# A change to a kernel

A Trainium2 kernel in raw Bass. Each change is traced through the code before it is run; then its result is given, and at the end why.

## The inputs

From the reference program:

~~~python
kernel_name = 'mk_sandwich_d1_jaxref_r4_667b44'
~~~

The reference program's inputs, by name, type and shape:

~~~text
L0_attn_x: float32 [2, 2048, 256]
L0_attn_Wq: float32 [1024, 256]
L0_attn_Wk: float32 [1024, 256]
L0_attn_Wv: float32 [1024, 256]
L0_attn_Wa: float32 [1024, 256]
L0_attn_ba: float32 [1024]
L0_attn_Wb: float32 [16, 256]
L0_attn_bb: float32 [16]
L0_attn_Wg: float32 [16, 256]
L0_attn_bg: float32 [16]
L0_attn_WaR: float32 [1024, 256]
L0_attn_baR: float32 [1024]
L0_attn_Wo: float32 [256, 1024]
L0_attn_ln_w: float32 [256]
L0_attn_ln_b: float32 [256]
L0_ffn_router_w: float32 [64, 256]
L0_ffn_e_bias: float32 [64]
L0_ffn_Wg: float32 [64, 256, 128]
L0_ffn_Wu: float32 [64, 256, 128]
L0_ffn_Wd: float32 [64, 128, 256]
L0_ffn_SWg: float32 [256, 256]
L0_ffn_SWu: float32 [256, 256]
L0_ffn_SWd: float32 [256, 256]
~~~

## The kernel

This version passes the check below. Parts that the changes do not touch are left out, as marked.

~~~python
import collections
from contextlib import ExitStack
import concourse.bass as bass
from concourse import mybir
ALU = mybir.AluOpType
ACT = mybir.ActivationFunctionType
F32 = mybir.dt.float32
AX_X = mybir.AxisListType.X
P = 128
C = 64
NB = 6
NW = 2
Q = 32
EPS = 1e-5
K_TINY = 1e-24
STREAMS = [(0, 0), (0, 1), (1, 0), (1, 1)]
# ... lines 17 to 33 left out
def order_of_jobs(n, chunks):
    front, route = n + 1 < chunks, n >= 1
    def two(kind):
        return [(kind, "0"), (kind, "1")]
    ends = [("A", f"{g}{h}") for g, h in STREAMS] * front
# ... lines 39 to 46 left out
class Order:
    def __init__(self, chunks):
        self.chunks = chunks
        self.engine, self.emptied, self.done, self.before = {}, {}, {}, {}
# ... lines 51 to 57 left out
                self.engine[n, name] = ("" if table is SMALL else "front_", table[kind])
                self.done[n, name] = (p, signalled)
                self.before[n, name] = (mine[p - banks][0], mine[p - banks][2]) if p >= banks else None
                self.emptied[n, name] = seen[table[kind]]
    def bank(self, t, n, name):
        p = self.done[n, name][0]
        return t.ps[p % NB] if self.engine[n, name][0] == "" else t.ps[NB + p % NW]
    def base(self, name, n):
        front, routed, ahead = min(n, self.chunks - 1), max(n - 1, 0), min(n, self.chunks - 2)
        return {"res_ready": ahead, "xhat_ready": ahead, "ln_var_ready": 2 * n + 2 * ahead, "plus_made": front,
                "queries_made": front, "coef_ready": 4 * front, "sel_ready": routed}[name]
def blank_before(n):
    return min(40 * n, TILES) if n < 2 else min(64 + 8 * n, TILES)
def wait_blank(eng, t, n):
    stored = sum(blank_before(m + 1) - blank_before(m) for m in range(n % 3, n + 1, 3))
    eng.wait_ge(t.sem[f"blank{n % 3}_stored"], 16 * stored)
def need(eng, t, name, value):
    if value > 0:
        eng.wait_ge(t.sem[name], value)
def wait_done(eng, t, o, n, name):
    eng.wait_ge(t.sem["front_mm" if o.engine[n, name][0] else "mm_done"], o.done[n, name][1])
def wait_emptied(eng, t, o, n, name):
    front, engine = o.engine[n, name]
    if engine == "out":
        eng.wait_ge(t.sem["out_emptied"], o.emptied[n, name])
    else:
        eng.wait_ge(t.sem["front_" + engine if front else engine + "_emptied"], o.emptied[n, name])
class Tensors:
    pass
def semaphores(nc, ctx, names):
    sems = {n: ctx.enter_context(nc.semaphore(n)) for n in names}
    return sems, [sems[n] for n in names]
def alloc_shared(nc, ctx):
    t = Tensors()
    def sb(name, shape, dtype=F32):
        return ctx.enter_context(nc.sbuf_tensor(name, shape, dtype))
    t.ident = sb("ident", [P, P])
    t.ps = [ctx.enter_context(nc.psum_tensor(f"bank{i}", [P, 512], F32)) for i in range(8)]
    names = ["consts_loaded", "x_loaded", "x_res_loaded",
             "mm_done", "front_mm", "dve_emptied", "act_emptied", "out_emptied", "front_dve", "front_act",
# ... lines 98 to 104 stand in the diff
             "sh_sig_ready", "sh_h_ready", "tab_stored", "tab_loaded", "tab_ready", "blank0_stored", "blank1_stored", "blank2_stored",
             "w_loaded", "xT_done", "gu_done", "hT_done", "y_done", "xT_ready", "sig_ready", "h_ready", "hT_ready", "y_ready",
             "sig_link", "h_link", "added0", "added1",
             "sums_loaded", "fin_sum", "fin_var", "fin_guess", "fin_rows", "fin_added"]
    names += [f"scattered{k}" for k in range(TOP)]
    names += [f"row_loaded{i}" for i in range(X_RING)] + [f"out_stored{i}" for i in range(4)]
    t.sem, t.sems = semaphores(nc, ctx, names)
    return t
def alloc_tail(nc, ctx, t):
    def sb(name, shape, dtype=F32):
        return ctx.enter_context(nc.sbuf_tensor(name, shape, dtype))
    t.tiny = sb("tiny", [P, 3])
    t.x_res, t.y = sb("x_res", [P, 256]), sb("y", [P, 256])
    t.xrow = [sb(f"xrow{i}", [P, ROW]) for i in range(2)]
    t.stats, t.mv, t.ln_tmp = sb("stats", [P, 4, 6]), sb("mv", [P, 4, 2]), sb("ln_tmp", [P, 4, 2])
    t.xfs = sb("xfs", [P, 2, P])
    t.shared = sb("shared", [P, 6 * 256])
    t.shg, t.shu, t.shd = (t.shared[:, 512 * i:512 * i + 512].rearrange("p (k n) -> p k n", n=256) for i in range(3))
    t.sh_sig, t.sh_h, t.sh_y = sb("sh_sig", [P, 2 * P]), sb("sh_h", [P, 2 * P]), sb("sh_y", [P, 256])
    t.squares = sb("squares", [P, 3 * P])
    t.upper, t.ones_sq = t.squares[:, 0:P], t.squares[:, P:2 * P]
    t.rw = t.squares[:, 2 * P:3 * P].rearrange("p (k n) -> p k n", n=E)
    t.route = sb("route", [P, 15 * E])
    (t.sel, t.sel_sum, t.place, t.score, t.sfc, t.work, t.page_at, t.room, t.page_top, t.total, t.rank, t.fresh,
     t.shift, pages0, pages1) = (t.route[:, E * i:E * i + E] for i in range(15))
    t.pages = [pages0, pages1]
    t.place8, t.place8_i = sb("place8", [P, TOP]), sb("place8_i", [P, TOP], I32)
    t.groups = sb("groups", [P, 160])
    t.e_bias, t.top = t.groups[:, 0:E], t.groups[:, E:2 * E].rearrange("p (g n) -> p g n", n=8)
    t.gsum, t.gtop, t.grep, t.gmask = (t.groups[:, 128 + 8 * i:136 + 8 * i] for i in range(4))
    t.row_id, t.wsum = sb("row_id", [P, 1]), sb("wsum", [P, 2])
    t.seen = sb("seen", [P, 6 * E])
    t.page_seen = t.seen[:, 0:3 * E].rearrange("p (k n) -> p k n", n=E)
    t.tile_of, t.page_order = sb("tile_of", [P, 3]), sb("page_order", [P, 3])
    t.order_i, t.tab_i = sb("order_i", [P, 3], I32), sb("tab_i", [P, 3], I32)
def alloc_attention(nc, ctx, t):
    def sb(name, shape):
        return ctx.enter_context(nc.sbuf_tensor(name, shape, F32))
    t.wq, t.wk, t.wa, t.war = (sb(n, [P, 2, 1024]) for n in ("wq", "wk", "wa", "war"))
    t.wv = sb("wv", [P, 2, 2, 512])
# ... lines 145 to 156 left out
    t.S, t.R = sb("S", [P, 16, C]), sb("R", [P, 16, C])
# ... lines 158 to 163 left out
    t.dec = t.z[:].rearrange("p g (u n) -> p g u n", n=C)
    t.dec_end = [sb(f"dec_end{i}", [P, 2, 16]) for i in range(2)]
# ... lines 166 to 169 left out
    t.pq = sb("pq", [P, 2, 16, C])
    t.rqplus = sb("rqplus", [P, 16, C])
    t.V, t.KRt = sb("V", [P, 16, C]), sb("KRt", [P, 16, C])
    t.bgz = sb("bgz", [P, 2, 16])
    t.beta = [sb(f"beta{i}", [P, 2, 16]) for i in range(2)]
    t.L = [sb("L_s", [P, 16, C]), sb("L_r", [P, 16, C])]
    t.T, t.N, t.Z = (sb(n, [P, 32, Q]) for n in ("T", "N", "Z"))
    t.D = t.T
    t.tri, t.step = sb("tri", [P, Q, Q]), sb("step", [P, 256])
    t.inv = [sb("inv_s", [P, 16, C]), sb("inv_r", [P, 16, C])]
# ... lines 180 to 204 left out
def bc(ap, n):
    p, u = ap.shape
    return ap.rearrange("p (u o) -> p u o", o=1).broadcast_to([p, u, n])
# ... lines 208 to 224 left out
def route_groups(nc, t, link):
    link(nc.vector.max(t.gtop[:], t.gsum[:]))
    link(nc.vector.memset(t.gtop[:, 4:8], BIG))
    link(nc.vector.match_replace(out=t.grep[:], in_to_replace=t.gtop[:], in_values=t.gsum[:], imm_value=-BIG))
    link(nc.vector.tensor_scalar(t.gmask[:], t.grep[:], -BIG, None, ALU.is_equal))
    link(nc.vector.tensor_tensor(t.sfc[:].rearrange("p (g e) -> p g e", e=8),
                                 t.sfc[:].rearrange("p (g e) -> p g e", e=8), bc(t.gmask[:], 8), ALU.mult))
def route_best(nc, t, link):
    link(nc.vector.max(t.gtop[:], t.sfc[:]))
    link(nc.vector.match_replace(out=t.work[:], in_to_replace=t.gtop[:], in_values=t.sfc[:], imm_value=-BIG))
# ... lines 235 to 241 left out
def route_pages(nc, t, link, ps, n):
    before, after = t.pages[(n + 1) % 2], t.pages[n % 2]
# ... lines 244 to 248 left out
    link(nc.vector.scalar_tensor_tensor(out=t.shift[:], in0=after[:], scalar=float(P), in1=t.page_top[:],
                                        op0=ALU.mult, op1=ALU.subtract))
# ... lines 251 to 256 left out
    link(nc.vector.scalar_tensor_tensor(out=t.place[:], in0=t.place[:], scalar=1.0, in1=t.sel[:],
                                        op0=ALU.add, op1=ALU.mult))
# ... lines 259 to 263 left out
        ins = nc.vector.scalar_tensor_tensor(out=t.page_seen[:, i, :], in0=t.pages[n % 2][:], scalar=t.tile_of[:, i:i + 1],
                                             in1=t.page_seen[:, i, :], op0=ALU.is_le, op1=ALU.add)
# ... lines 266 to 286 left out
    for w, at in ((t.shg, 0), (t.shu, 256)):
# ... lines 288 to 296 left out
    return mm
def rank_matmuls(nc, t, ps):
    nc.tensor.matmul(ps[:, 0:E], t.upper[:, :], t.sel[:], start=True, stop=True)
    return nc.tensor.matmul(ps[:, E:2 * E], t.ones_sq[:, :], t.sel_sum[:], start=True, stop=True)
def invert_diagonal(nc, t, link):
    link(nc.vector.memset(t.tri[:].rearrange("p c i -> p (c i)")[:, 0:Q * Q:Q + 1], 1.0))
def invert_steps(nc, t, link, begin, end):
    s = t.tri
    for k in range(begin, end):
        rest = Q - 1 - k
        if k == 1:
            link(nc.vector.scalar_tensor_tensor(out=s[:, 0, 2:Q], in0=s[:, 1, 2:Q], scalar=s[:, 0, 1:2], in1=s[:, 0, 2:Q],
                                                op0=ALU.mult, op1=ALU.add))
        elif k == Q - 2:
            link(nc.vector.scalar_tensor_tensor(out=s[:, 0:k, Q - 1], in0=s[:, 0:k, k], scalar=s[:, k, Q - 1:Q],
                                                in1=s[:, 0:k, Q - 1], op0=ALU.mult, op1=ALU.add))
        else:
            step = t.step[:, 0:k * rest].rearrange("p (c i) -> p c i", i=rest)
            link(nc.vector.tensor_tensor(step, s[:, 0:k, k:k + 1].broadcast_to([P, k, rest]), over(s[:, k, k + 1:Q], k), ALU.mult))
            link(nc.vector.tensor_tensor(s[:, 0:k, k + 1:Q], s[:, 0:k, k + 1:Q], step, ALU.add))
def norm_matmul(nc, t, ps, i):
    squares = t.tri[:].rearrange("p c i -> p (c i)")
    for m in range(2):
        mm = nc.tensor.matmul(ps[:, 256 * m:256 * m + 256], t.ones_pair[:, :],
                              squares[:, 512 * i + 256 * m:512 * i + 256 * m + 256], start=True, stop=True)
    return mm
def key_norms(nc, t, link, sums):
    link(nc.scalar.activation(sums, sums, ACT.Ln, bias=t.tiny[:, 1:2]))
    nc.scalar.activation(sums, sums, ACT.Exp, scale=-0.5).then_inc(t.sem["norm_ready"], 1)
def gate_matmuls(nc, t, ps):
    for b in range(2):
        for j in range(2):
            r = slice(C * (j ^ b), C * (j ^ b) + C)
            dst = ps[r, b:32 + b:2]
            for kt in range(2):
                nc.tensor.matmul(dst, t.xnT[:, kt, C * b:C * b + C], t.wbg[:, kt, j, :], start=(kt == 0), stop=False)
            at = C * (j ^ b)
            mm = nc.tensor.matmul(dst, t.ones_pair[at:at + 1, at:at + C],
                                  t.bg_bias[at:at + 1, :, :].rearrange("p g u -> p (g u)")[:, b:32:2],
                                  start=False, stop=True)
# ... lines 337 to 344 stand in the diff
def attention(nc, t, chunks, X, d):
    o = Order(chunks)
    with nc.Block() as block:
        half = [slice(8 * h, 8 * h + 8) for h in range(2)]
        def flags(n):
            return n + 1 < chunks, n >= 1, n + 2 < chunks
        @block.sync
        def _(sp):
            def blank_pages(n, begin, end):
                for i in range(begin, end):
                    sp.dma_start(d.table[P * i + 1:P * i + P + 1, :], t.blank[:, :]).then_inc(
                        t.sem[f"blank{n % 3}_stored"], 16)
            for n in range(chunks):
                front, route, ahead = flags(n)
                first = blank_before(n)
                sp.dma_start(d.acc1[P * n:P * n + P, :], t.blank[:, 0:256]).then_inc(t.sem["zero_stored"], 16)
                blank_pages(n, first, (3 * first + blank_before(n + 1)) // 4)
                if ahead:
                    need(sp, t, "res_ready", o.base("res_ready", n))
                    for b in range(2):
                        sp.dma_start(t.x_new[C * b:C * b + C, :], X(n + 2, b)).then_inc(t.sem["x_loaded"], 16)
                sp.wait_ge(t.sem["x2_made"], n + 1)
                for b in range(2):
                    sp.dma_start(d.x2(n, b), t.y[C * b:C * b + C, :]).then_inc(t.sem["x2_stored"], 16)
                for b in range(2):
                    sp.dma_start(t.x_res[C * b:C * b + C, :], X(n, b)).then_inc(t.sem["x_res_loaded"], 16)
                blank_pages(n, (3 * first + blank_before(n + 1)) // 4, (first + blank_before(n + 1)) // 2)
                sp.wait_ge(t.sem["N_ready"], n + 1)
                blank_pages(n, (first + blank_before(n + 1)) // 2, blank_before(n + 1))
                sp.wait_ge(t.sem["sh_ready"], n + 1)
                for b in range(2):
                    sp.dma_start(d.acc(n, b), t.sh_y[C * b:C * b + C, :]).then_inc(t.sem["sh_stored"], 16)
            sp.dma_start(d.acc1[P * chunks:P * chunks + P, :], t.blank[:, 0:256]).then_inc(t.sem["zero_stored"], 16)
            sp.wait_ge(t.sem["x_loaded"], 32 * (chunks - 2))
            for n in range(chunks - 3, chunks):
                wait_blank(sp, t, n)
            sp.wait_ge(t.sem["zero_stored"], 16 * (chunks + 1))
            sp.wait_ge(t.sem["x_res_loaded"], 32 * chunks)
            sp.wait_ge(t.sem["x2_stored"], 32 * chunks)
            sp.wait_ge(t.sem["sh_stored"], 32 * chunks)
        @block.tensor
        def _(pe):
# ... lines 387 to 390 left out
            def four(banks, unit, pairs, first=True, last=True, whole=False):
                for i in range(8):
                    for m, (lhsT, rhs) in enumerate(pairs):
# ... lines 394 to 396 left out
                        for s in range(2):
                            u = unit(i, s)
                            for j in range(2):
                                r, to = slice(C * j, C * j + C), slice(C * (j ^ s), C * (j ^ s) + C)
# ... lines 401 to 413 left out
            def products(ps, h, pairs):
                for i, u in enumerate(range(8 * h, 8 * h + 8)):
                    for m, (lhsT, rhs) in enumerate(pairs):
                        for j in range(2):
                            r = slice(C * j, C * j + C)
# ... lines 419 to 433 left out
            def triangles(n):
                need(pe, t, "plus_made", o.base("plus_made", n + 1))
                for g in range(2):
                    crossed(n, f"A{g}", [(of(t.kplus[g]), of(t.kminus[g]))])
            def values(n):
                for h in range(2):
                    ps = begin(n, f"V{h}")
                    for b in range(2):
                        for kt in range(2):
                            for j in range(2):
                                r = slice(C * (j ^ b), C * (j ^ b) + C)
# ... lines 445 to 451 left out
            for n in range(chunks):
                front, route, ahead = flags(n)
                if front:
                    ps = begin(n, "XT")
                    need(pe, t, "xhat_ready", o.base("xhat_ready", n))
# ... lines 457 to 477 left out
                need(pe, t, "queries_made", o.base("queries_made", n))
                for i in range(4):
                    ps = begin(n, f"PQ{i}")
                    for m in range(4):
                        u = 4 * i + m
                        for j in range(2):
                            r = slice(C * j, C * j + C)
                            mm = nc.tensor.matmul(ps[r, 2 * C * m:2 * C * m + 2 * C], t.kminus[0][r, u, :],
                                                  t.pq[r, :, u, :], start=True, stop=True)
# ... lines 487 to 495 left out
                for h in range(2):
                    units(n, f"RQ{h}", h, [(of(t.kminus[1]), of(t.rqplus))])
# ... lines 498 to 502 left out
                        projection(n, f"q{i}", t.wq, i)
                ps = begin(n, "SG")
                shared_up(nc, t, ps).then_inc(t.sem["front_mm"], 1)
                pe.wait_ge(t.sem["N_ready"], n + 1)
                for g in range(2):
                    ps = begin(n, f"Z{g}")
                    for u in range(16):
                        for j in range(2):
                            top, low = slice(C * j, C * j + Q), slice(C * j + Q, C * j + C)
                            mm = nc.tensor.matmul(ps[top, Q * u:Q * u + Q], t.L[g][low, u, 0:Q], t.N[low, 16 * g + u, :],
                                                  start=True, stop=True)
                    mm.then_inc(t.sem["mm_done"], 1)
                pe.wait_ge(t.sem["T_ready"], n + 1)
                for g in range(2):
                    wait_emptied(pe, t, o, n, f"Z{g}")
                    ps = begin(n, f"X{g}")
                    for u in range(16):
                        for j in range(2):
                            top = slice(C * j, C * j + Q)
                            mm = nc.tensor.matmul(ps[top, Q * u:Q * u + Q], t.T[top, 16 * g + u, :],
                                                  t.Z[top, 16 * g + u, :], start=True, stop=True)
                    mm.then_inc(t.sem["mm_done"], 1)
                pe.wait_ge(t.sem["B_ready"], n + 1)
                wait_emptied(pe, t, o, n, "X0")
                pe.wait_ge(t.sem["inv_s_ready"], n + 1)
                crossed(n, "U", [(of(t.inv[0]), of(t.B))])
                wait_emptied(pe, t, o, n, "U1")
                crossed(n, "PR", [(lambda r, u: t.pq[r, 0, u, :], of(t.S)),
                                  (lambda r, u: t.pqT[r, u, 0, :], of(t.U))])
                for h in range(2):
                    units(n, f"SU{h}", h, [(of(t.kT[0]), of(t.U))])
                if front:
                    pe.wait_ge(t.sem["keys_squared"], n + 1)
                    for i in range(2):
                        ps = begin(n, f"NS{i}")
                        norm_matmul(nc, t, ps, i).then_inc(t.sem["front_mm"], 1)
                O = [begin(n, "O0"), begin(n, "O1")]
                ins = four(O, pair_unit, [(of(t.S), lambda r, u: t.pq[r, 1, u, :]), (of(t.R), of(t.rqplus)),
                                          (of(t.U), lambda r, u: t.pqT[r, u, 1, :])], last=False, whole=True)
                ins[1].then_inc(t.sem["O_begun"], 1)
# ... lines 543 to 549 stand in the diff
                wait_emptied(pe, t, o, n, "W1")
                for ins in four(O, pair_unit, [(of(t.B), of(t.rqT))], first=False, whole=True):
                    ins.then_inc(t.sem["O_done"], 1)
                for h in range(2):
                    units(n, f"RU{h}", h, [(of(t.kT[1]), of(t.B))])
                if front:
                    triangles(n)
                if route:
                    ps = begin(n, "RK")
                    pe.wait_ge(t.sem["sel_ready"], o.base("sel_ready", n + 1))
                    rank_matmuls(nc, t, ps).then_inc(t.sem["front_mm"], 1)
                ps = begin(n, "OUT")
                for h in range(2):
                    wait_emptied(pe, t, o, n, f"O{h}")
                for hp in range(8):
                    both = t.V[:, 2 * hp:2 * hp + 2, :].rearrange("p b n -> p (b n)")
                    mm = nc.tensor.matmul(ps[:, 0:256], both, t.wo[:, hp, :], start=(hp == 0), stop=(hp == 7))
                mm.then_inc(t.sem["mm_done"], 1)
                if front:
                    values(n)
        @block.vector
        def _(dve):
            links = [0]
            def link(ins):
                links[0] += 1
                ins.then_inc(t.sem["dve_link"], 1)
                dve.wait_ge(t.sem["dve_link"], links[0])
            def mm(n, name):
                wait_done(dve, t, o, n, name)
                return o.bank(t, n, name)
            def ln_stats(i, src):
                link(nc.vector.bn_stats(t.stats[:, i, :], src))
                nc.vector.bn_aggr(t.mv[:, i, :], t.stats[:, i, :]).then_inc(t.sem["ln_var_ready"], 1)
            def ln_apply(i, order, dst, src):
                dve.wait_ge(t.sem["ln_guess_ready"], order)
                dve.wait_ge(t.sem["ln_var_ready"], order)
                return nc.vector.tensor_scalar(dst, src, t.mv[:, i, 0:1], t.ln_tmp[:, i, 1:2],
                                               ALU.subtract, ALU.mult)
            def masked(n):
                dve.wait_ge(t.sem["coef_ready"], o.base("coef_ready", n + 1))
                for g, h in STREAMS:
                    ps = mm(n, f"A{g}{h}")
                    nc.vector.tensor_tensor(even_odd(t.L[g], h), blk(ps[:, :]), even_odd(t.L[g], h),
                                            ALU.mult).then_inc(t.sem["dve_emptied"], 1)
# ... lines 594 to 598 left out
            for n in range(chunks):
                front, route, ahead = flags(n)
                norms = o.base("ln_var_ready", n)
# ... lines 602 to 620 left out
                for h in range(2):
                    ps = mm(n, f"KS{h}")
                    nc.vector.tensor_tensor(even_odd(t.B, h), even_odd(t.V, h), blk(ps[:, :]),
                                            ALU.subtract).then_inc(t.sem["dve_emptied"], 1)
                wait_emptied(dve, t, o, n, "KS1")
                nc.vector.tensor_tensor(t.B[:], t.B[:], bc(t.beta[n % 2][:, 0, :], C), ALU.mult).then_inc(t.sem["B_ready"], 1)
# ... lines 627 to 632 left out
                for i in range(4):
                    ps = mm(n, f"PQ{i}")
                    nc.vector.tensor_tensor(t.pqT[:, 4 * i:4 * i + 4, :, :].rearrange("p u g n -> p u (g n)"),
                                            ps[:, :].rearrange("p (u n) -> p u n", n=2 * C),
                                            over(t.pq_mask[:].rearrange("p g n -> p (g n)"), 4),
                                            ALU.mult).then_inc(t.sem["dve_emptied"], 1)
                if front:
                    wait_emptied(dve, t, o, n, "BG")
                    beta = t.beta[(n + 1) % 2]
                    link(nc.vector.tensor_scalar(beta[:], t.bgz[:], 1.0, None, ALU.add))
                    nc.vector.reciprocal(beta[:], beta[:]).then_inc(t.sem["beta_ready"], 1)
                invert_steps(nc, t, link, 15, 20)
                if ahead:
                    wait_done(dve, t, o, n, "XT")
                    ln_apply(1, norms + 4, t.xhat[:, :], t.res[(n + 2) % 3][:, :]).then_inc(t.sem["xhat_ready"], 1)
                for h in range(2):
                    ps = mm(n, f"RQ{h}")
                    nc.vector.tensor_tensor(t.rqT[:, half[h], :], blk(ps[:, :]), over(t.pq_mask[:, 1, :], 8),
                                            ALU.mult).then_inc(t.sem["dve_emptied"], 1)
                invert_steps(nc, t, link, 20, Q - 1)
                nc.vector.transpose(t.N[:].rearrange("p n i -> p i n"),
                                    t.tri[:].rearrange("p c i -> p i c")).then_inc(t.sem["N_ready"], 1)
                nc.vector.transpose(t.T[:].rearrange("p n c -> p c n"), t.tri[:]).then_inc(t.sem["T_ready"], 1)
                if front:
                    wait_done(dve, t, o, n, "KT11")
                    running_sum(n, 0)
                    running_sum(n, 1)
                dve.wait_ge(t.sem["sh_sig_ready"], n + 1)
                shared_hidden_on_vector(nc, t, link, mm(n, "SG")).then_inc(t.sem["front_dve"], 1)
                if route:
                    wait_emptied(dve, t, o, n, "RL")
                    route_scores(nc, t, link)
                    route_groups(nc, t, link)
                    route_best(nc, t, link)
                for h in range(2):
                    r, rest = even_odd(t.BR, h), even_odd(t.KRt, h)
                    ps = mm(n, f"PR{h}")
                    nc.vector.tensor_tensor(r, even_odd(t.V, h), blk(ps[:, :]),
                                            ALU.subtract).then_inc(t.sem["dve_emptied"], 1)
# ... lines 672 to 679 stand in the diff
                if front:
                    keys = t.k[:].rearrange("p u n -> p (u n)")
                    dve.wait_ge(t.sem["norm_ready"], n + 1)
                    link(nc.vector.tensor_tensor(keys, keys, t.tri[:].rearrange("p c i -> p (c i)"), ALU.mult))
                    dve.wait_ge(t.sem["dec_ready"], 2 * n + 2)
                    c2 = t.c[:].rearrange("p g u n -> p g (u n)")
                    nc.vector.tensor_tensor(c2, over(keys, 2), c2, ALU.mult)
                    nc.vector.tensor_tensor(t.kplus_both[:], over(keys, 2), t.z[:], ALU.mult).then_inc(t.sem["plus_made"], 1)
                    nc.vector.tensor_tensor(t.pq[:, 0, :, 1:C], t.k[:, :, 1:C], t.dec[:, 0, :, 0:C - 1], ALU.mult)
                    nc.vector.tensor_copy(t.pq[:, 0, :, 0:1], t.k[:, :, 0:1])
                dve.wait_ge(t.sem["O_begun"], n + 1)
                for h in range(2):
# ... lines 692 to 702 stand in the diff
                                            ALU.add).then_inc(t.sem["dve_emptied"], 1)
                if front:
                    masked(n)
                if route:
                    route_pages(nc, t, link, mm(n, "RK"), n)
                    dve.sem_inc(t.sem["front_dve"], 1)
                ps = mm(n, "OUT")
                dve.wait_ge(t.sem["x2_stored"], 32 * n + 32)
                nc.vector.tensor_tensor(t.y[:], ps[:, 0:256], t.res[n % 3][:], ALU.add).then_inc(t.sem["dve_emptied"], 1)
                if route:
                    if n >= 2:
                        wait_scattered(dve, t, n - 1)
                    route_record(nc, t, link, t.xrow[n % 2])
                    count_pages(nc, t, n)
                wait_emptied(dve, t, o, n, "OUT")
        @block.scalar
        def _(act):
            links = [0]
            def link(ins):
                links[0] += 1
                ins.then_inc(t.sem["act_link"], 1)
                act.wait_ge(t.sem["act_link"], links[0])
            def mm(n, name):
                wait_done(act, t, o, n, name)
                return o.bank(t, n, name)
            def empty(n, name, dst):
                ps = mm(n, name)
                nc.scalar.copy(dst, blk(ps[:, :])).then_inc(t.sem["act_emptied"], 1)
            def front_copy(n, name, dst):
                ps = mm(n, name)
                nc.scalar.copy(dst, blk(ps[:, :])).then_inc(t.sem["front_act"], 1)
            def ln_guess(i, order):
                act.wait_ge(t.sem["ln_var_ready"], order)
                link(nc.scalar.activation(t.ln_tmp[:, i, 0:1], t.mv[:, i, 1:2], ACT.Ln, bias=t.tiny[:, 2:3]))
                nc.scalar.activation(t.ln_tmp[:, i, 1:2], t.ln_tmp[:, i, 0:1], ACT.Exp,
                                     scale=-0.5).then_inc(t.sem["ln_guess_ready"], 1)
            def diagonal(n, g):
                wait_emptied(act, t, o, n, f"A{g}1")
                for q in (0, 2):
                    r = slice(Q * q, Q * q + Q)
                    ins = nc.scalar.copy(t.D[r, 16 * g:16 * g + 16, :], t.L[g][r, :, 0:Q])
# ... lines 744 to 755 left out
            def decays(n, gate):
                act.wait_ge(t.sem["scan_done"], 2 * n + gate + 1)
                link(nc.scalar.activation(t.dec[:, gate, :, :], t.c[:, gate, :, :], ACT.Exp, scale=-1.0))
                nc.scalar.activation(t.c[:, gate, :, :], t.c[:, gate, :, :], ACT.Exp).then_inc(t.sem["dec_ready"], 1)
# ... lines 760 to 762 left out
            def decay_state(n, g, state):
                for h in range(2):
                    wait_emptied(act, t, o, n, f"{'SR'[g]}U{h}")
                    for u in range(8 * h, 8 * h + 8):
                        ins = nc.scalar.activation(state[:, u, :], state[:, u, :], ACT.Copy,
                                                   scale=t.dec_end[n % 2][:, g, u:u + 1])
# ... lines 769 to 772 left out
            for n in range(chunks):
                front, route, ahead = flags(n)
                norms = o.base("ln_var_ready", n)
                need(act, t, "queries_made", o.base("queries_made", n))
# ... lines 777 to 790 left out
                if front:
                    exp_gate(n, 1)
                    need(act, t, "beta_ready", n)
# ... lines 794 to 808 left out
                if front:
                    front_copy(n, "q0", t.q[:, half[0], :])
                    front_copy(n, "q1", t.q[:, half[1], :])
# ... lines 812 to 814 left out
                act.wait_ge(t.sem["N_ready"], n + 1)
                def inverse_diagonal(q):
                    r = slice(Q * q, Q * q + Q)
                    return nc.scalar.copy(t.inv[0][r, :, Q * (q % 2):Q * (q % 2) + Q], t.N[r, 0:16, :])
                inverse_diagonal(0)
                inverse_diagonal(1)
                for g in range(2):
                    ps = mm(n, f"Z{g}")
                    for j in range(2):
                        r = slice(C * j, C * j + Q)
                        ins = nc.scalar.copy(t.Z[r, 16 * g:16 * g + 16, :], ps[r, :].rearrange("p (u n) -> p u n", n=Q))
                    ins.then_inc(t.sem["act_emptied"], 1)
                inverse_diagonal(2)
                inverse_diagonal(3).then_inc(t.sem["inv_s_ready"], 1)
                for g in range(2):
                    ps = mm(n, f"X{g}")
                    for j in range(2):
                        r = slice(C * j, C * j + Q)
                        ins = nc.scalar.copy(t.inv[g][r, :, Q:2 * Q], ps[r, :].rearrange("p (u n) -> p u n", n=Q))
                    ins.then_inc(t.sem["act_emptied"], 1)
                if front:
                    tri = t.tri[:].rearrange("p c i -> p (c i)")
                    act.wait_ge(t.sem["T_ready"], n + 1)
# ... lines 838 to 855 left out
                act.sem_inc(t.sem["sh_ready"], 1)
                for h in range(2):
                    empty(n, f"W{h}", even_odd(t.B, h))
                for h in range(2):
                    act.wait_ge(t.sem["O_done"], 2 * n + h + 1)
                    nc.scalar.copy(by_pair(t.V[:], h), o.bank(t, n, f"O{h}")[:, :].rearrange("p (a b n) -> p a b n", b=2, n=C)).then_inc(t.sem["out_emptied"], 1)
                decay_state(n, 0, t.S)
                if front:
                    diagonal(n, 0)
                    diagonal(n, 1)
                decay_state(n, 1, t.R)
                if front:
                    empty_values(n)
        @block.gpsimd
        def _(pool):
            def diagonal(n):
                for g in range(2):
                    wait_emptied(pool, t, o, n, f"A{g}1")
                    for q in (1, 3):
                        r = slice(Q * q, Q * q + Q)
                        ins = nc.gpsimd.tensor_copy(t.D[r, 16 * g:16 * g + 16, :], t.L[g][r, :, Q:2 * Q])
                    ins.then_inc(t.sem["pool_diag"], 1)
                pool.wait_ge(t.sem["pool_diag"], 2 * n + 4)
            diagonal(-1)
            for n in range(chunks):
                front, route, ahead = flags(n)
                if n >= 2:
                    pool.wait_ge(t.sem["rec_ready"], n - 1)
                    for m in range(max(n - 1, 0) if n > 2 else 0, n):
                        wait_blank(pool, t, m)
                    scatter_row(nc, t, d.table, t.xrow[(n - 1) % 2], 0)
                    scatter_row(nc, t, d.table, t.xrow[(n - 1) % 2], 1)
                    pool.wait_ge(t.sem["x2_made"], n + 1)
                    scatter_row(nc, t, d.table, t.xrow[(n - 1) % 2], 2)
                    pool.wait_ge(t.sem["xf_ready"], n + 1)
                    scatter_row(nc, t, d.table, t.xrow[(n - 1) % 2], 3)
                    pool.wait_ge(t.sem["B_ready"], n + 1)
                    scatter_row(nc, t, d.table, t.xrow[(n - 1) % 2], 4)
                    wait_scattered(pool, t, n - 1, range(5))
# ... lines 895 to 916 stand in the diff
        half = [slice(8 * h, 8 * h + 8) for h in range(2)]
        @block.sync
        def _(sp):
            for b in range(2):
                sp.dma_start(t.x_new[C * b:C * b + C, :], X(0, b)).then_inc(t.sem["x_loaded"], 16)
            for b in range(2):
                sp.dma_start(t.xrow[1][C * b:C * b + C, 0:256], X(1, b)).then_inc(t.sem["x_res_loaded"], 16)
            for dst, src in consts:
                sp.dma_start(dst, src).then_inc(t.sem["consts_loaded"], 16)
            for dst, src in late:
                sp.dma_start(dst, src).then_inc(t.sem["late_loaded"], 16)
            sp.wait_ge(t.sem["x_res_loaded"], 32)
            sp.wait_ge(t.sem["consts_loaded"], 16 * len(consts))
            sp.wait_ge(t.sem["late_loaded"], 16 * len(late))
        @block.gpsimd
        def _(pool):
            nc.gpsimd.memset(t.tiny[:, 0:1], -K_TINY)
            nc.gpsimd.memset(t.tiny[:, 1:2], K_TINY)
            nc.gpsimd.memset(t.tiny[:, 2:3], EPS).then_inc(t.sem["tiny_ready"], 1)
            nc.gpsimd.memset(t.restart[:], 1.0).then_inc(t.sem["pool_link"], 1)
            pool.wait_ge(t.sem["pool_link"], 1)
            nc.gpsimd.memset(t.restart[:].rearrange("p (u n) -> p u n", n=C)[:, :, 0:1], 0.0).then_inc(
                t.sem["restart_ready"], 1)
            nc.gpsimd.memset(t.S[:], 0.0)
            nc.gpsimd.memset(t.page_at[:], 0.0)
            nc.gpsimd.memset(t.room[:], 0.0)
            nc.gpsimd.memset(t.page_top[:], float(P))
            nc.gpsimd.memset(t.pages[0][:], 0.0)
            nc.gpsimd.memset(t.pages[1][:], 0.0)
            nc.gpsimd.memset(t.page_seen[:], 0.0)
            nc.gpsimd.memset(t.sel_sum[:], 0.0)
            nc.gpsimd.memset(t.ones_sq[:], 1.0)
            nc.gpsimd.memset(t.R[:], 0.0)
            nc.gpsimd.memset(t.y[:], 0.0)
            nc.gpsimd.memset(t.x_res[:], 0.0)
            nc.gpsimd.memset(t.inv[0][:], 0.0)
            nc.gpsimd.memset(t.inv[1][:], 0.0)
            pool.wait_ge(t.sem["front_act"], 2)
            nc.gpsimd.tensor_tensor(t.tri[:].rearrange("p c i -> p (c i)"), t.k[:].rearrange("p u n -> p (u n)"),
# ... lines 956 to 962 stand in the diff
                nc.gpsimd.tensor_tensor(t.kminus[g][:], t.k[:], t.c[:, g, :, :], ALU.mult)
                nc.gpsimd.tensor_tensor(t.kplus[g][:], t.k[:], t.dec[:, g, :, :], ALU.mult)
            nc.gpsimd.tensor_copy(t.pq[:, 0, :, 0:1], t.k[:, :, 0:1])
            nc.gpsimd.tensor_tensor(t.pq[:, 0, :, 1:C], t.k[:, :, 1:C], t.dec[:, 0, :, 0:C - 1], ALU.mult)
            pool.wait_ge(t.sem["front_act"], 3)
            nc.gpsimd.tensor_tensor(t.pq[:, 1, :, :], t.q[:], t.dec[:, 0, :, :], ALU.mult)
            nc.gpsimd.tensor_tensor(t.rqplus[:], t.q[:], t.dec[:, 1, :, :], ALU.mult)
        @block.vector
        def _(dve):
            links = [0]
            def link(ins):
                links[0] += 1
                ins.then_inc(t.sem["dve_link"], 1)
                dve.wait_ge(t.sem["dve_link"], links[0])
            dve.wait_ge(t.sem["x_loaded"], 32)
            dve.wait_ge(t.sem["x_res_loaded"], 32)
            for i, (src, dst) in enumerate(((t.x_new, t.res[0]), (t.res[0], t.xhat), (t.xrow[1], t.res[1]), (t.res[1], t.xhat))):
                if i == 3:
                    dve.wait_ge(t.sem["front_mm"], 1)
                link(nc.vector.bn_stats(t.stats[:, i, :], src[:, 0:256]))
                nc.vector.bn_aggr(t.mv[:, i, :], t.stats[:, i, :]).then_inc(t.sem["ln_var_ready"], 1)
                dve.wait_ge(t.sem["ln_guess_ready"], i + 1)
                dve.wait_ge(t.sem["ln_var_ready"], i + 1)
                ins = nc.vector.tensor_scalar(dst[:, :], src[:, 0:256], t.mv[:, i, 0:1], t.ln_tmp[:, i, 1:2],
                                              ALU.subtract, ALU.mult)
                if i % 2 == 0:
                    link(ins)
                else:
                    ins.then_inc(t.sem["xhat_ready"], 1)
            dve.wait_ge(t.sem["consts_loaded"], 16 * len(consts))
            link(nc.vector.tensor_scalar(t.neg_bias[:], t.gate_bias[:], -1.0, None, ALU.mult))
            for gate in range(2):
                for i in range(2):
                    dve.wait_ge(t.sem["front_mm"], 1 + 2 * gate + i + 1)
                    nc.vector.tensor_tensor(
                        t.z[:, gate, 512 * i:512 * i + 512].rearrange("p (m n) -> p m n", n=P),
                        t.ps[2 * gate + i][:, :].rearrange("p (m n) -> p m n", n=P),
                        bc(t.gate_bias[:, gate, 4 * i:4 * i + 4], P), ALU.add).then_inc(t.sem["front_dve"], 1)
            dve.wait_ge(t.sem["restart_ready"], 1)
# ... lines 1002 to 1007 left out
            link(nc.vector.tensor_scalar(t.beta[0][:], t.bgz[:], 1.0, None, ALU.add))
            nc.vector.reciprocal(t.beta[0][:], t.beta[0][:]).then_inc(t.sem["beta_ready"], 1)
# ... lines 1010 to 1012 left out
            dve.wait_ge(t.sem["dec_ready"], 2)
            nc.vector.tensor_copy(t.dec_end[0][:], t.dec[:, :, :, C - 1])
# ... lines 1015 to 1044 left out
        def _(act):
            links = [0]
            def link(ins):
                links[0] += 1
                ins.then_inc(t.sem["act_link"], 1)
                act.wait_ge(t.sem["act_link"], links[0])
# ... lines 1051 to 1078 left out
            for gate in range(2):
                act.wait_ge(t.sem["scan_done"], gate + 1)
                link(nc.scalar.activation(t.dec[:, gate, :, :], t.c[:, gate, :, :], ACT.Exp, scale=-1.0))
                nc.scalar.activation(t.c[:, gate, :, :], t.c[:, gate, :, :], ACT.Exp).then_inc(t.sem["dec_ready"], 1)
# ... lines 1083 to 1091 left out
def last_tile(nc, t, d, chunks):
    before, row = t.xrow[(chunks - 1) % 2], t.xrow[chunks % 2]
    with nc.Block() as block:
# ... lines 1095 to 1099 left out
        def _(dve):
            links = [0]
            def link(ins):
                links[0] += 1
                ins.then_inc(t.sem["dve_link"], 1)
                dve.wait_ge(t.sem["dve_link"], links[0])
            def layernorm(i, order, dst, src):
# ... lines 1107 to 1110 left out
                return nc.vector.tensor_scalar(dst, src, t.mv[:, i, 0:1], t.ln_tmp[:, i, 1:2], ALU.subtract, ALU.mult)
# ... lines 1112 to 1134 left out
            def link(ins):
                links[0] += 1
                ins.then_inc(t.sem["act_link"], 1)
                act.wait_ge(t.sem["act_link"], links[0])
# ... lines 1139 to 1261 left out
            def link(ins):
                links[0] += 1
                ins.then_inc(t.sem["sig_link"], 1)
                act.wait_ge(t.sem["sig_link"], links[0])
# ... lines 1266 to 1316 left out
def finish(nc, t, d, out, blocks):
    out_rows = out.rearrange("b t d -> (b t) d").rearrange("(n p m) d -> n p m d", p=P, m=4)
    with nc.Block() as block:
# ... lines 1320 to 1328 left out
        def _(dve):
            links = [0]
            def link(ins):
                links[0] += 1
                ins.then_inc(t.sem["dve_link"], 1)
                dve.wait_ge(t.sem["dve_link"], links[0])
            for b in range(blocks):
# ... lines 1336 to 1347 left out
                for m in range(4):
                    ins = nc.vector.tensor_scalar(v[:, m, :], v[:, m, :], mv[:, m, 0:1], rstd[:, m:m + 1],
                                                  ALU.subtract, ALU.mult)
# ... lines 1351 to 1463 left out
    two = lambda m: np.concatenate([m, m]).astype(np.float32)
# ... lines 1465 to 1484 left out
~~~

## The check

Each version is built for the chip and then run in the instruction-level simulator with its race detector on. The run must end, and the outputs must be finite and agree with the reference within bounds. A version can fail by a data race, a semaphore race, a deadlock, NaN or inf, wrong values, a read of memory that it has not written, or a refusal by the build. The simulator fills memory that was never written with NaN and refuses most reads of bytes that still belong to an earlier tile.

## Change 1, to the kernel above

~~~diff
--- before.py
+++ after.py
@@ -98,7 +98,7 @@
              "dve_link", "act_link", "ln_var_ready", "ln_guess_ready", "xhat_ready", "x2_made", "res_ready",
              "keys_squared", "norm_ready", "bg_exp_ready", "beta_ready", "key_ready",
              "coef_ready", "act_diag", "pool_diag", "restart_ready", "queries_made",
-             "N_ready", "T_ready", "inv_s_ready", "inv_r_ready", "B_ready", "BR_ready", "O_begun", "O_done",
+             "N_ready", "T_ready", "inv_s_ready", "inv_r_begun", "inv_r_ready", "B_ready", "BR_ready", "O_begun", "O_done",
              "scan_done", "log_ready", "dec_ready", "plus_made", "states_ready", "pool_link", "xf_ready",
              "x2_stored", "sh_stored", "sh_ready", "sel_ready", "rec_ready", "zero_stored",
              "late_loaded", "zeros_ready", "tiny_ready",
@@ -337,8 +337,8 @@
     return mm
 def gate_exp(nc, t, ps):
     return nc.scalar.activation(t.bgz[:].rearrange("p g u -> p (g u)"), ps[:, 0:32], ACT.Exp, scale=-1.0)
-def row_coefficients(nc, t, beta):
-    for g, h in STREAMS:
+def row_coefficients(nc, t, beta, streams):
+    for g, h in streams:
         half = slice(8 * h, 8 * h + 8)
         nc.gpsimd.tensor_tensor(t.L[g][:, half, :], bc(beta[:, g, half], C), over(t.neg_strict[:], 8),
                                 ALU.mult).then_inc(t.sem["coef_ready"], 1)
@@ -543,7 +543,6 @@
                 ps = begin(n, "SD")
                 wait_emptied(pe, t, o, n, "SG")
                 shared_down(nc, t, ps).then_inc(t.sem["front_mm"], 1)
-                wait_emptied(pe, t, o, n, "X1")
                 pe.wait_ge(t.sem["inv_r_ready"], n + 1)
                 pe.wait_ge(t.sem["BR_ready"], 2 * n + 2)
                 crossed(n, "W", [(of(t.inv[1]), of(t.BR))])
@@ -672,8 +671,7 @@
                     wait_emptied(dve, t, o, n, f"PR{h}")
                     link(nc.vector.tensor_scalar(r, r, -1.0, 1.0, ALU.max, ALU.min))
                     wait_emptied(dve, t, o, n, "KR1")
-                    link(nc.vector.tensor_tensor(r, r, rest, ALU.subtract))
-                    nc.vector.tensor_tensor(r, r, bc(t.beta[n % 2][:, 1, h:16:2], C), ALU.mult).then_inc(t.sem["BR_ready"], 1)
+                    nc.vector.tensor_tensor(r, r, rest, ALU.subtract).then_inc(t.sem["BR_ready"], 1)
                 if route:
                     dve.wait_ge(t.sem["sel_ready"], o.base("sel_ready", n + 1))
                     route_weights(nc, t, link, t.xrow[n % 2])
@@ -692,11 +690,6 @@
                     ps = mm(n, f"SU{h}")
                     nc.vector.tensor_tensor(t.S[:, half[h], :], blk(ps[:, :]), t.S[:, half[h], :],
                                             ALU.add).then_inc(t.sem["dve_emptied"], 1)
-                if front:
-                    wait_emptied(dve, t, o, n, "q1")
-                    nc.vector.tensor_tensor(t.pq[:, 1, :, :], t.q[:], t.dec[:, 0, :, :], ALU.mult)
-                    nc.vector.tensor_tensor(t.rqplus[:], t.q[:], t.dec[:, 1, :, :], ALU.mult)
-                    nc.vector.tensor_copy(t.dec_end[(n + 1) % 2][:], t.dec[:, :, :, C - 1]).then_inc(t.sem["queries_made"], 1)
                 for h in range(2):
                     ps = mm(n, f"RU{h}")
                     nc.vector.tensor_tensor(t.R[:, half[h], :], blk(ps[:, :]), t.R[:, half[h], :],
@@ -895,22 +888,41 @@
                 pool.wait_ge(t.sem["N_ready"], n + 1)
                 for q in range(4):
                     r = slice(Q * q, Q * q + Q)
-                    ins = nc.gpsimd.tensor_copy(t.inv[1][r, :, Q * (q % 2):Q * (q % 2) + Q], t.N[r, 16:32, :])
+                    ins = nc.gpsimd.tensor_tensor(t.inv[1][r, :, Q * (q % 2):Q * (q % 2) + Q], t.N[r, 16:32, :],
+                                                  bc(t.beta[n % 2][r, 1, :], Q), ALU.mult)
+                ins.then_inc(t.sem["inv_r_begun"], 1)
+                pool.wait_ge(t.sem["inv_r_begun"], n + 1)
+                if front:
+                    wait_done(pool, t, o, n, "Z1")
+                    pool.wait_ge(t.sem["beta_ready"], n + 1)
+                    row_coefficients(nc, t, t.beta[(n + 1) % 2], STREAMS[0:2])
+                    pool.wait_ge(t.sem["coef_ready"], o.base("coef_ready", n) + 2)
+                wait_emptied(pool, t, o, n, "X1")
+                for j in range(2):
+                    r = slice(C * j, C * j + Q)
+                    ins = nc.gpsimd.tensor_tensor(t.inv[1][r, :, Q:2 * Q], t.inv[1][r, :, Q:2 * Q],
+                                                  bc(t.beta[n % 2][r, 1, :], Q), ALU.mult)
                 ins.then_inc(t.sem["inv_r_ready"], 1)
                 pool.wait_ge(t.sem["inv_r_ready"], n + 1)
                 if front:
-                    wait_done(pool, t, o, n, "Z1")
-                    pool.wait_ge(t.sem["beta_ready"], n + 1)
-                    row_coefficients(nc, t, t.beta[(n + 1) % 2])
+                    row_coefficients(nc, t, t.beta[(n + 1) % 2], STREAMS[2:4])
                 if n >= 2:
                     pool.wait_ge(t.sem["BR_ready"], 2 * n + 1)
                     scatter_row(nc, t, d.table, t.xrow[(n - 1) % 2], 5)
                     pool.wait_ge(t.sem["BR_ready"], 2 * n + 2)
                     scatter_row(nc, t, d.table, t.xrow[(n - 1) % 2], 6)
+                if front:
+                    pool.wait_ge(t.sem["dec_ready"], 2 * n + 2)
+                    wait_emptied(pool, t, o, n, "q1")
                     pool.wait_ge(t.sem["O_begun"], n + 1)
+                    nc.gpsimd.tensor_tensor(t.pq[:, 1, :, :], t.q[:], t.dec[:, 0, :, :], ALU.mult)
+                    nc.gpsimd.tensor_tensor(t.rqplus[:], t.q[:], t.dec[:, 1, :, :], ALU.mult)
+                    nc.gpsimd.tensor_copy(t.dec_end[(n + 1) % 2][:], t.dec[:, :, :, C - 1]).then_inc(t.sem["queries_made"], 1)
+                if n >= 2:
                     scatter_row(nc, t, d.table, t.xrow[(n - 1) % 2], 7)
                     wait_scattered(pool, t, n - 1)
                 if front:
+                    pool.wait_ge(t.sem["queries_made"], o.base("queries_made", n) + 1)
                     diagonal(n)
 def first_front(nc, t, X, d, consts, late):
     with nc.Block() as block:
@@ -956,7 +968,7 @@
                                     t.k[:].rearrange("p u n -> p (u n)"), ALU.mult).then_inc(t.sem["keys_squared"], 1)
             pool.wait_ge(t.sem["beta_ready"], 1)
             pool.wait_ge(t.sem["late_loaded"], 16 * len(late))
-            row_coefficients(nc, t, t.beta[0])
+            row_coefficients(nc, t, t.beta[0], STREAMS)
             pool.wait_ge(t.sem["key_ready"], 1)
             for g in range(2):
                 pool.wait_ge(t.sem["dec_ready"], g + 1)
~~~

### Trace

1. Hunks in order.
 - Names: adds the semaphore `inv_r_begun`.
 - `row_coefficients`: gains a `streams` argument; touches `t.L[g]`, `coef_ready`.
 - PE: drops `wait_emptied(pe, t, o, n, "X1")` before W.
 - DVE, BR: drops the product with `t.beta[n % 2][:, 1, h:16:2]`; `BR_ready` moves to the subtraction.
 - DVE, after SU: drops the q1 wait and the writes of `pq[:, 1]`, `rqplus`, `dec_end`, and the `queries_made` increment.
 - Pool: scales `inv[1]` by beta in two parts, splits the coefficients, takes over the query products, waits on `queries_made` before `diagonal`.
 - `first_front`: passes all of `STREAMS`.

2. Does the algebra hold? Before, row c, unit u of BR was multiplied by beta[c,1,u], then W contracted `of(t.inv[1])` with `of(t.BR)`. Contraction runs over partitions, so the row factor may sit on the stationary operand: inv[1][c,u,:]·beta[c,1,u]. Nonzero blocks of inv[1] per 64-row half: top rows, columns 0:32 (from N); low rows, columns 32:64 (from N); top rows, columns 32:64 (from X). The loop over q covers the first two with rows 32q..32q+31; the loop over j covers the third with rows 0:32 and 64:96. The low-left block is the zero memset. Each block is scaled exactly once. X itself comes from `t.T`, `t.Z`, neither scaled. The unit order agrees with `row_coefficients`, which pairs `beta[:, g, half]` with `t.L[g][:, half, :]`.

3. Shapes and legality. `t.beta[n % 2][r, 1, :]` is [32,16]; `bc(..., Q)` gives [32,16,32], equal to `t.N[r, 16:32, :]` and the output slice. All are SBUF; the Trainium skill's PSUM page bars GpSimd from PSUM, and no new operand is there. The query products have the same shapes as the DVE lines, and `first_front` runs the same forms on GpSimd.

4. Are semaphore bases per block? `o.base("coef_ready", 0)` is 0 although `first_front` makes four increments, and `ln_var_ready` is 0 after four. The printed numbering therefore presumes a restart; the clearing line is not shown. On that numbering `beta_ready` is n+1 after trip n, and pool's `n + 1` fits.

5. beta, who writes before the read? Trip 0 reads beta[0], from `first_front`. Trip 1 reads beta[1], written in DVE trip 0 and awaited by pool there with `beta_ready >= 1`. The last trip, chunks-1, reads what trip chunks-2 awaited. Can DVE overwrite beta[n%2] in trip n+1 while pool still reads? Pool's read ends before `inv_r_ready` n+1, PE waits for that before W, RU follows W through the emptied B, and DVE waits for RU in trip n. Closed.

6. X1 wait lost on PE. ACT writes inv[1] columns 32:64, increments `act_emptied`; pool has `wait_emptied(pool, t, o, n, "X1")`, rewrites, increments `inv_r_ready`; PE waits `inv_r_ready`. Order is transitive. Could pool's first scaling collide with ACT's X copy? q=0,2 write columns 0:32; q=1,3 write rows 32:64 and 96:128. Disjoint from X's rows and columns. The in-place product starts after ACT's copy. The final increment sits on the j=1 product; j=0 ran earlier on the same GpSimd queue, and each Q7 core takes its shares in sequence, with completion requiring all cores.

7. Coefficients. STREAMS[0:2] are (0,0),(0,1), bringing `coef_ready` to 4n+2, which pool awaits; STREAMS[2:4] bring 4n+4, which `masked` awaits as base(n+1). Trips: 0 gives 2 then 4; 1 gives 6 then 8; the last has no front. L[0] and L[1] are both rewritten only after `wait_done(pool, t, o, n, "Z1")`, the last printed reader of L. No other engine increments the count.

8. BR. The clamp is linked, `KR1` is awaited, the subtraction increments: still 2n+2 per trip. The beta read is gone, so nothing remains to link.

9. Query products on pool. Reads: `q`, guarded by q1 emptied; `dec`, guarded by `dec_ready` 2n+2. Writes: `pq[:,1]` and `rqplus`, last read by the O group; `ins[1].then_inc(t.sem["O_begun"], 1)` follows those matmuls, RQ and PQ came earlier, and the PSUM page says matmuls complete in program order. Pool waits `O_begun` n+1. `dec_end[(n+1)%2]` was last read by ACT in trip n-1, before its trip-n X1 copy, which pool awaited.

10. Who overwrites the inputs next? `q` and the z behind `dec` in trip n+1: ACT begins with `need(act, t, "queries_made", ...)` of n+1. The body of `exp_gate` and of `running_sum` is left out; whether DVE writes z there cannot be seen.

11. The less obvious loss: `queries_made` used to come from DVE after its writes of `pq[:, 0]`, and so covered them for PE. Now pool increments it, without waiting on those writes. What orders PE's PQ read of both halves in trip n+1? After the `pq[:, 0]` copies DVE runs the SU additions, RU additions and `masked`, all with `dve_emptied`. ACT's `decay_state(n, 0, t.S)` waits for `SU` emptied, which is later on DVE than those copies, and `decay_state(n, 1, t.R)` for RU.

12. Does PE join that chain before PQ? In trip n, `wait_emptied(pe, ..., "O1")` is ACT's copy before `decay_state`, so it does not help. `values(n)` and the first jobs of n+1 reuse banks; `order_of_jobs` puts four A jobs at the end of a front trip, and their six-bank successors must wait for DVE's `masked` to empty them. The V fill copies, KS and the state wait for S stand in or near lines left out. KS cannot use S before its DVE addition. The chain is very likely, though the line is hidden.

13. Cycle? Pool waits X1 (ACT, from PE X, needing `T_ready` from DVE): none waits on pool's later output. `O_begun` precedes PE's wait for `inv_r_ready`, and pool issues that earlier anyway. DVE's route from BR to `O_begun` waits on ACT and PE only. `masked` needs `coef_ready`, given before `O_begun`. `diagonal` waits A11, which needs no `queries_made` of this trip. Last trip: no query block, and the scatter 7 drops its pacing wait, while `rec_ready` still guards its row.

14. Weighing. Every printed access closes. The riskiest is PE's read of `pq[:, 0]`, no longer covered by `queries_made`; it is closed by the DVE `dve_emptied` increments of SU, RU and A, through ACT's state decay and bank reuse. If that failed, a data race would come first. The forecast is a pass.

Verdict before the run: it passes the check (chance of passing: 83 in 100).

### Result

The version passed the check. It also gave the right result on a Trainium2 chip.

## Why change 1 passed

A near version failed with a data race:

~~~text
RaceCondition: Serialization hazard (Pool instruction with Q7 core 2 reading SBUF partitions 32-47 then Pool instruction with Q7 core 0 reading SBUF partitions 32-47): the earlier instruction is Pool instruction #54 and engine Pool is only synchronized with Pool instructions through #51 when the current instruction issues; two Q7 cores both reading, or both writing, the same 16 SBUF partitions at the same time can corrupt data and hang the Pool engine (seen on trn2 hardware). Make the Pool engine wait for the earlier instruction's completion before it issues the current one.
Earlier instruction:
[cut]
~~~

From that version to this one:

~~~diff
--- before.py
+++ after.py
@@ -923,4 +923,5 @@
                     wait_scattered(pool, t, n - 1)
                 if front:
+                    pool.wait_ge(t.sem["queries_made"], o.base("queries_made", n) + 1)
                     diagonal(n)
 def first_front(nc, t, X, d, consts, late):
~~~

The likeliest place to break is on the Pool queue itself, not between engines. The change puts three Pool instructions, starting at partition 0, just before `diagonal(n)`: the products into `t.pq` and `t.rqplus` and the copy into `t.dec_end`. `diagonal` then copies rows with q = 1, 3, whose operands start at partitions 32 and 96.

In an operand starting at 0, core 2 handles partitions 32-47; in one starting at 32, core 0 does. The message gives the deciding rule: two Q7 cores must not both read, or both write, the same 16 partitions at once. The GPSIMD page adds that consecutive Pool instructions are no barrier.

The near version lacked only `pool.wait_ge(t.sem["queries_made"], o.base("queries_made", n) + 1)`. Its message names exactly core 2 then core 0 on 32-47, synchronized only through #51. #54 is likely the `dec_end` copy, whose completion increments `queries_made`.

Before the change the queries ran on DVE, and the A11 wait reached back over the coefficients through `masked`, which awaits `coef_ready`. The other new switches have waits too: `inv_r_begun` before the first coefficients, `coef_ready` before the j products (starts 0 and 64), `inv_r_ready` after them.

The trace in hindsight. The forecast was right, but the deciding risk was not examined: step 1 lists the `queries_made` wait before `diagonal`, and no later step asks what it is for. Steps 6 and 9 check Pool against ACT and PE, not Pool cores against each other across operands that start at 0, 32, 64 or 96. Steps 10 and 12 rested on left-out lines: the body of `exp_gate`, the job order after `ends`, and the KS code. The pass settles for the simulator that PE's read of `pq[:, 0]` is ordered; which line orders it stays unprinted.

To carry over. When work is moved onto the Pool queue beside instructions whose operands start at a different partition, check that Pool waits for the earlier one's completion wherever different Q7 cores would both read, or both write, the same 16 partitions.
